# A change to a kernel

A Trainium2 kernel in raw Bass. Each change is traced through the code before it is run; then its result is given, and at the end why.

## The inputs

The reference program's inputs, by name, type and shape:

~~~text
x: float32 [64, 32, 128]
ctx_1024: float32 [64, 257, 128]
mask_Bx1xSxS2_ik1: int32 [64, 1, 32, 257]
L0_xattn_Wq: float32 [128, 128]
L0_xattn_bq: float32 [128]
L0_xattn_Wk: float32 [128, 128]
L0_xattn_bk: float32 [128]
L0_xattn_Wv: float32 [128, 128]
L0_xattn_bv: float32 [128]
L0_xattn_Wo: float32 [128, 128]
L0_xattn_bo: float32 [128]
L0_attn_Wqkv: float32 [128, 384]
L0_attn_bqkv: float32 [384]
L0_attn_W1p: float32 [128, 64]
L0_attn_W2p: float32 [128, 64]
L0_attn_plucker_scale: float32 [16]
L0_attn_Wout: float32 [128, 128]
L0_attn_bout: float32 [128]
L0_ffn_gate_w: float32 [8, 128]
L0_ffn_w13_weight: float32 [8, 512, 128]
L0_ffn_w2_weight: float32 [8, 128, 256]
L1_xattn_W_q: float32 [128, 128]
L1_xattn_b_q: float32 [128]
L1_xattn_W_k: float32 [128, 128]
L1_xattn_b_k: float32 [128]
L1_xattn_W_v: float32 [128, 128]
L1_xattn_b_v: float32 [128]
L1_xattn_W_o: float32 [128, 128]
L1_xattn_b_o: float32 [128]
L1_attn_W1: float32 [128, 384]
L1_attn_b1: float32 [384]
L1_attn_W2: float32 [128, 128]
L1_attn_b2: float32 [128]
L1_ffn_W_router: float32 [128, 8]
L1_ffn_b_router: float32 [8]
L1_ffn_W1: float32 [8, 128, 512]
L1_ffn_b1: float32 [8, 512]
L1_ffn_W2: float32 [8, 512, 128]
L1_ffn_b2: float32 [8, 128]
~~~

## The kernel

This version passes the check below. Parts that the changes do not touch are left out, as marked.

~~~python
from contextlib import ExitStack
import concourse.bass as bass
from concourse import mybir
F32 = mybir.dt.float32
I32 = mybir.dt.int32
ALU = mybir.AluOpType
ACT = mybir.ActivationFunctionType
X = mybir.AxisListType.X
B, S, SK, D = 64, 32, 257, 128
H, DH = 16, 8
GB = 4
NG = B // GB
J = 4
NGR = H // J
U = GB * NGR
KM = 256
E_N = 8
F0, F1 = 256, 512
EPS = 1e-5
BIG = 1e9
LOWEST = 3.0e38
STREAMS = 2
CONST = {}
_at = 0
for _n, _w in (("ident", 128), ("head_q", 4), ("head_qn", 4), ("quad", 4), ("fold", 32), ("causal0", 32),
               ("tril", 32), ("causal1", 32), ("order8", 128), ("order4", 32), ("tail_block", 512),
               ("jmat", 96), ("head_p", 4), ("group_p", 4), ("half", 1), ("mhalf", 1), ("eps", 1)):
    CONST[_n] = (_at, _at + _w)
    _at += _w
NCONST = _at
BCOL = {n: k for k, n in enumerate(("bq0", "bk0", "bv0", "bq1", "bk1", "bv1",
                                    "sq0", "sk0", "sv0", "sq1", "sk1", "sv1", "plucker"))}
NBCOL = len(BCOL) + 4 * E_N
BROW = {"o0": 0, "so0": 128, "o1": 256, "so1": 384, "router": 512}
NBROW = 520
def stream_steps(s):
    out = [("mask", s, 0, 0)]
    out += [("kproj", s, l, c) for l in range(2) for c in range(2)]
    out += [("vproj", s, 0, c) for c in range(4)]
    out += [("kvtail", s, 0, 0)]
    for l in range(2):
        out += [("ln", s, l, 0), ("lnT", s, l, 0), ("qproj", s, l, 0)]
        lead = 4
        for w in range(U // 2 + 3):
            if w < U // 2:
                out += [("scores", s, l, 2 * w), ("scores", s, l, 2 * w + 1)]
            if 1 <= w <= U // 2:
                out += [("ptrans", s, l, w - 1)]
            if 2 <= w <= U // 2 + 1:
                out += [("pv", s, l, w - 2)]
            if w == U // 2:
                out += [("tailT", s, l, 0)]
        out += [("tailV", s, l, 0), ("norm", s, l, 0), ("oT", s, l, 0), ("oproj", s, l, 0)]
        out += [("ln", s, l, 1), ("lnT", s, l, 1), ("qk", s, l, 0), ("vrep", s, l, 0)]
        if l == 0:
            out += [("lines", s, l, 0), ("linesT", s, l, 0), ("jlines", s, l, 0)]
        out += [("sscore", s, l, 0), ("sptrans", s, l, 0), ("spv", s, l, 0),
                ("norm", s, l, 1), ("oT", s, l, 1), ("oproj", s, l, 1)]
        out += [("ln", s, l, 2), ("lnT", s, l, 2), ("route", s, l, 0)]
        for e in range(E_N + 1):
            if e < E_N:
                out += [("up", s, l, e)]
            if e:
                out += [("down", s, l, e - 1)]
        if l == 1:
            out += [("wT", s, l, 0), ("wb2", s, l, 0)]
    out += [("store", s, 0, 0)]
    return out
FILLS = ("kproj", "vproj", "kvtail", "lnT", "qproj", "scores", "ptrans", "tailT", "oT", "oproj", "qk", "vrep",
         "lines", "linesT", "jlines", "sscore", "sptrans", "route", "up", "down", "wT", "wb2")
STEP_TIME = {"mask": 0.1, "kproj": 0.85, "vproj": 0.85, "kvtail": 0.4, "ln": 1.2, "lnT": 0.8, "qproj": 1.4,
             "scores": 0.45, "ptrans": 0.25, "pv": 0.45, "tailT": 0.6, "tailV": 0.5, "norm": 1.0, "oT": 1.0,
             "oproj": 0.8, "qk": 1.8, "vrep": 0.9, "lines": 3.0, "linesT": 1.0, "jlines": 1.0, "sscore": 4.0,
             "sptrans": 1.2, "spv": 0.9, "route": 3.0, "up": 0.9, "down": 0.3, "wT": 0.6, "wb2": 0.4, "store": 0.1}
LAG = 22.0
def build_order():
    timed = []
    for s in range(STREAMS):
        t = s * LAG
        for k, step in enumerate(stream_steps(s)):
            timed.append((t, s, k, step))
            t += STEP_TIME[step[0]]
    return [step for _, _, _, step in sorted(timed)]
WCOL = {}
_at = 0
for _n, _w in (("q0", 128), ("k0", 128), ("q1", 128), ("k1", 128), ("v01", 256), ("o0", 128), ("o1", 128),
# ... lines 87 to 90 left out
WSQ = _at
SETUP_LOADS = 5
EXPERT_LOADS = 4
def perceiver(nc, x_d, ctx_d, mask_d, wsq_d, w13_d, w2a_d, w1_d, w2b_d, const_d, bcol_d, brow_d, b2_d, out_d):
    order = build_order()
# ... lines 96 to 98 left out
    before = {}
    last = [None] * ring
    fills = [step for step in order if step[0] in FILLS]
    for n, step in enumerate(fills):
        bank_of[step] = n % ring
        before[step] = last[n % ring]
        last[n % ring] = step
    with ExitStack() as ctx:
        def sb(name, shape, dt=F32):
            return ctx.enter_context(nc.sbuf_tensor(name, shape, dt))
        def each(name, shape, dt=F32):
            return [sb(f"{name}{s}", shape, dt) for s in range(STREAMS)]
        def sem(name):
            return ctx.enter_context(nc.semaphore(name))
        def sems(name):
            return [sem(f"{name}{s}") for s in range(STREAMS)]
        bank = [ctx.enter_context(nc.psum_tensor(f"bank{k}", [128, 512], F32)) for k in range(ring)]
        attn_out = [ctx.enter_context(nc.psum_tensor(f"attn_out{s}", [128, 512], F32)) for s in range(STREAMS)]
        cst = sb("cst", [128, NCONST])
        bcol = sb("bcol", [128, NBCOL])
        brow = sb("brow", [128, NBROW])
# ... lines 120 to 126 left out
        def c(name, rows=128):
            a, b = CONST[name]
            return cst[0:rows, a:b]
        def w(name):
            a, b = WCOL[name]
            return wsq[:, a:b]
        def bc(name, rows=128):
            return bcol[0:rows, BCOL[name]:BCOL[name] + 1]
        ident = c("ident")
# ... lines 136 to 143 left out
        KT = each("KT", [128, 2, GB, SK])
        V = each("V", [128, 2 * GB, 2, 128])
# ... lines 146 to 151 left out
        xn = each("xn", [128, D])
        xnT = each("xnT", [128, D])
        qs = each("qs", [128, 256])
        BQ = each("BQ", [128, GB, J, S])
        P = each("P", [128, U, SK])
        def over_weights(s, k, rows, *shape):
            names = "a b c"[:2 * len(shape) - 1]
            sizes = dict(zip(names.split(), shape))
            return (P[s][0:rows, :, :].rearrange("p u k -> p (u k)")[:, 512 * k:512 * k + 512]
                    .rearrange(f"p ({names}) -> p {names}", **sizes))
        xnR = [over_weights(s, 0, 128, GB, NGR, S) for s in range(STREAMS)]
        KB = [over_weights(s, 1, 128, GB, NGR, S) for s in range(STREAMS)]
        VB = [over_weights(s, 2, 128, GB, NGR, 32) for s in range(STREAMS)]
        sS = [over_weights(s, 3, 128, U, S) for s in range(STREAMS)]
        sP = [over_weights(s, 4, 128, U, S) for s in range(STREAMS)]
        LQ = [over_weights(s, 5, 96, GB, J, S) for s in range(STREAMS)]
        LK = [over_weights(s, 6, 96, GB, NGR, S) for s in range(STREAMS)]
# ... lines 169 to 173 left out
        PT = each("PT", [128, 2, 512])
        tT = each("tT", [U, 128])
        On = each("On", [128, 512])
        OT = each("OT", [128, 128])
# ... lines 178 to 186 left out
        sc = each("sc", [128, E_N])
        sc2 = each("sc2", [128, E_N])
        col = each("col", [128, 4])
# ... lines 190 to 194 left out
        HT = PT
# ... lines 196 to 200 left out
        kT_done, v_done, kvtail_done, vtail_done = sems("kT_done"), sems("v_done"), sems("kvtail_done"), sems("vtail_done")
        stats_done, mean_done, eps_done, rstd_done = sems("stats_done"), sems("mean_done"), sems("eps_done"), sems("rstd_done")
        xn_done, xnT_done, xnR_done = sems("xn_done"), sems("xnT_done"), sems("xnR_done")
        q_done, qk_done, bq_done, kb_done, vb_done = sems("q_done"), sems("qk_done"), sems("bq_done"), sems("kb_done"), sems("vb_done")
        max_done, exp_done = sems("max_done"), sems("exp_done")
        pt_act, pt_vec, pv_done, tail_done = sems("pt_act"), sems("pt_vec"), sems("pv_done"), sems("tail_done")
        attn_done, rsum_done, wsel_done, on_done, oT_done = (
            sems("attn_done"), sems("rsum_done"), sems("wsel_done"), sems("on_done"), sems("oT_done"))
# ... lines 209 to 211 left out
        soft, sexp_done, spt_done = sems("softmax_step"), sems("sexp_done"), sems("spt_done")
        route_step, gate_exp, comb_done, comT_done = sems("route_step"), sems("gate_exp"), sems("comb_done"), sems("comT_done")
# ... lines 214 to 216 left out
        def at(i, l, n, k):
            return i * (2 * n) + (l * n + k)
        def wait(eng, semaphore, value):
            if not (isinstance(value, int) and value <= 0):
                eng.wait_ge(semaphore, value)
        def fill_count(step):
            n = fills.index(step)
            return n // ring + 1, (len(fills) - 1 - n % ring) // ring + 1
        def wait_full(eng, i, step):
            k, n = fill_count(step)
            eng.wait_ge(bank_full[bank_of[step]], i * n + k)
        def read(step):
            kind, s, l, m = step
            return {
                "kproj": (kT_done[s], 4, 2 * l + m + 1), "vproj": (v_done[s], 4, m + 1),
                "kvtail": (kvtail_done[s], 3, 3), "lnT": (xnT_done[s], 6, 3 * l + m + 1),
                "qproj": (q_done[s], 2, l + 1),
                "scores": (max_done[s], 2 * U, m + 1) if l == 0 else (exp_done[s], 2 * U, U + m + 1),
                "ptrans": (pt_act[s] if m % 2 else pt_vec[s], U // 2, l * U // 4 + m // 2 + 1),
                "tailT": (tail_done[s], 2, l + 1), "oT": (oT_done[s], 4, 2 * l + m + 1),
                "oproj": (x_done[s], 21, 10 * l + m + 1), "qk": (qk_done[s], 2, l + 1),
                "vrep": (vb_done[s], 2, l + 1), "lines": (p4_done[s], 1, 1), "linesT": (lT_done[s], 1, 1),
                "jlines": (lq_done[s], 2, 2), "sscore": (soft[s], 7, 1 + 3 * l),
                "sptrans": (spt_done[s], 2, l + 1), "route": (route_step[s], ROUTE_N, 1 + l * ROUTE_0),
                "up": ((h_vec[s], 12, m + 1) if l == 0 else (h_act[s], 4, m // 2 + 1) if m % 2 else
                       (h_vec[s], 12, 8 + m // 2 + 1)),
                "down": (x_done[s], 21, 10 * l + 3 + m), "wT": (comT_done[s], 1, 1), "wb2": (x_done[s], 21, 21),
            }[kind]
        def pt_ready(i, s, l, m):
            semaphore, n, k = read(("ptrans", s, l, m))
            return semaphore, i * n + k
        def wait_empty(eng, i, step):
            if before[step] is not None:
                semaphore, n, k = read(before[step])
                eng.wait_ge(semaphore, i * n + k)
            else:
                semaphore, n, k = read(last[bank_of[step]])
                wait(eng, semaphore, i * n)
        @block.sync
        def _(sp):
            for dst, src in ((cst[:, :], const_d), (bcol[:, :], bcol_d), (brow[:, :], brow_d), (wsq[:, :], wsq_d),
                             (b2[:, :], b2_d)):
                sp.dma_start(dst, src).then_inc(constants_in, 16)
            def load(i):
                for s in range(STREAMS):
                    wait(sp, xpb_done[s], i * 4)
                    sp.dma_start(xin[s][:, :], x_d[i * STREAMS + s]).then_inc(x_in[s], 16)
                    wait(sp, kvtail_done[s], i * 3)
                    wait(sp, v_done[s], i * 4)
                    wait(sp, kT_done[s], i * 4)
                    sp.dma_start(ctxT[s][:, :], ctx_d[i * STREAMS + s]).then_inc(ctx_in[s], 16)
                    wait(sp, max_done[s], i * (2 * U) - U)
                    for j in range(J):
                        sp.dma_start(maskb[s][32 * j:32 * j + 32, :, :],
                                     mask_d[i * STREAMS + s].rearrange("b q k -> q b k")).then_inc(mask_in[s], 16)
            load(0)
            for dst, src in ((w13[:, :, :], w13_d), (w2a[:, :, :, :], w2a_d), (w1[:, :, :], w1_d),
                             (w2b[:, :, :, :], w2b_d)):
                sp.dma_start(dst, src).then_inc(experts_in, 16)
            def store(i):
                for s in range(STREAMS):
                    sp.wait_ge(x_done[s], i * 21 + 21)
                    sp.dma_start(out_d[i * STREAMS + s], xs[s][:, :]).then_inc(x_out[s], 16)
            with sp.Fori(1, turns) as i:
                load(i)
                store(i - 1)
            store(turns - 1)
            for s in range(STREAMS):
                sp.wait_ge(x_out[s], turns * 16)
        @block.gpsimd
        def _(pool):
            pool.wait_ge(constants_in, 16 * SETUP_LOADS)
            nc.gpsimd.tensor_scalar(jscaled[:, :], c("jmat", 96), bc("plucker", 96), None,
                                    ALU.mult).then_inc(jscaled_done, 1)
            def taken():
                pool.sem_inc(pool_took, 1)
            def turn(i):
                for kind, s, l, m in order:
                    if kind == "mask":
                        pool.wait_ge(mask_in[s], i * 64 + 64)
                        taken()
                        nc.gpsimd.tensor_scalar(mbias[s], maskb[s][:, :, :], 0, BIG, ALU.is_equal,
                                                ALU.mult).then_inc(mask_bias[s], 1)
                    elif kind == "ln":
                        pool.wait_ge(mean_done[s], at(i, l, 3, m + 1))
                        nc.gpsimd.tensor_tensor(veps[s][:, :], mv[s][:, 1:2], c("eps"), ALU.add).then_inc(eps_done[s], 1)
                        pool.wait_ge(eps_done[s], at(i, l, 3, m + 1))
                        nc.gpsimd.tensor_tensor(rstd[s][:, :], veps[s][:, :], c("mhalf"),
                                                ALU.pow).then_inc(rstd_done[s], 1)
                        if m < 2:
                            src = xin[s] if (l, m) == (0, 0) else xs[s]
                            row = BROW[("o" if m == 0 else "so") + str(l)]
                            nc.gpsimd.tensor_tensor(xpb[s][:, :], src[:, :], brow[:, row:row + D],
                                                    ALU.add).then_inc(xpb_done[s], 1)
                    elif kind == "lnT" and m == 1:
                        pool.wait_ge(xnT_done[s], at(i, l, 3, 2))
                        taken()
                        nc.gpsimd.tensor_copy(xnR[s][:, :, :, :],
                                              xnT[s][:, :].rearrange("p (b s) -> p b s", b=GB).unsqueeze(2)
                                              .broadcast_to((128, GB, NGR, S))).then_inc(xnR_done[s], 1)
                    elif kind == "lines":
                        pool.wait_ge(p4_done[s], i + 1)
                        nc.gpsimd.tensor_tensor(pa[s][:, :], p4[s][:, 0, :], p4[s][:, 1, :],
                                                ALU.mult).then_inc(lines_step[s], 1)
                        nc.gpsimd.tensor_tensor(pb[s][:, :], p4[s][:, 2, :], p4[s][:, 3, :],
                                                ALU.mult).then_inc(lines_step[s], 1)
                        pool.wait_ge(lines_step[s], i * 6 + 2)
                        nc.gpsimd.tensor_tensor(ln6[s][:, :], pa[s][:, :], pb[s][:, :],
                                                ALU.subtract).then_inc(lines_step[s], 1)
                        pool.wait_ge(lines_step[s], i * 6 + 3)
                        nc.gpsimd.tensor_tensor(lsq[s][:, :], ln6[s][:, :], ln6[s][:, :],
                                                ALU.mult).then_inc(lines_step[s], 1)
                        pool.wait_ge(lss_done[s], i + 1)
                        nc.gpsimd.tensor_tensor(lnn[s][:, :], lss[s][:, :], c("half").broadcast_to((128, H)),
                                                ALU.pow).then_inc(lines_step[s], 1)
                        pool.wait_ge(lrn_done[s], i * 2 + 2)
                        nc.gpsimd.tensor_tensor(pa[s][:, :].rearrange("p (h c) -> p h c", c=6),
                                                ln6[s][:, :].rearrange("p (h c) -> p h c", c=6),
                                                lrn[s][:, :].unsqueeze(2).broadcast_to((128, H, 6)),
                                                ALU.mult).then_inc(lines_step[s], 1)
            turn(0)
            with pool.Fori(1, turns) as i:
                turn(i)
        @block.tensor
        def _(pe):
            pe.wait_ge(constants_in, 16 * SETUP_LOADS)
            pe.wait_ge(jscaled_done, 1)
            def turn(i):
                for step in order:
# ... lines 346 to 366 left out
                    elif kind == "lnT":
                        pe.wait_ge(xn_done[s], at(i, l, 3, m + 1))
                        nc.tensor.transpose(ps[:, 0:128], xn[s][:, :], ident).then_inc(full, 1)
                    elif kind == "qproj":
                        pe.wait_ge(xnT_done[s], at(i, l, 3, 1))
                        nc.tensor.matmul(ps[:, 0:128], w(f"q{l}"), xnT[s][:, :], start=True,
                                         stop=True).then_inc(full, 1)
                    elif kind == "scores":
                        b, g = divmod(m, NGR)
                        if m == 0:
                            pe.wait_ge(bq_done[s], at(i, l, 2, 1))
                            pe.wait_ge(kT_done[s], i * 4 + 4)
                            pe.wait_ge(kvtail_done[s], i * 3 + 3)
                        a = 32 * g
                        nc.tensor.matmul(ps[:, 0:SK], BQ[s][a:a + 32, b, :, :], KT[s][a:a + 32, l, b, :],
                                         start=True, stop=True).then_inc(full, 1)
                    elif kind == "ptrans":
                        pe.wait_ge(exp_done[s], at(i, l, U, 2 * m + 2))
# ... lines 385 to 435 left out
                    elif kind == "linesT":
                        pe.wait_ge(lines_step[s], i * 6 + 6)
                        nc.tensor.transpose(ps[0:96, 0:128], pa[s][:, :], ident).then_inc(full, 1)
                    elif kind == "jlines":
                        pe.wait_ge(lT_done[s], i + 1)
                        nc.tensor.matmul(ps[0:96, 0:128], jscaled[:, :], lT[s][:, :], start=True,
                                         stop=True).then_inc(full, 1)
                    elif kind == "sscore":
                        pe.wait_ge(bq_done[s], at(i, l, 2, 2))
                        pe.wait_ge(kb_done[s], at(i, l, 1, 1))
                        if l == 0:
                            pe.wait_ge(lq_done[s], i * 2 + 2)
# ... lines 448 to 468 left out
                    elif kind == "route":
                        pe.wait_ge(xnT_done[s], at(i, l, 3, 3))
                        nc.tensor.matmul(ps[:, 0:E_N], xnT[s][:, :], w(f"gate{l}"), start=True,
                                         stop=True).then_inc(full, 1)
                    elif kind == "up":
                        if isinstance(i, int) and m == 0:
                            pe.wait_ge(experts_in, 16 * EXPERT_LOADS)
                        wt = w13 if l == 0 else w1
                        for k in range(4):
# ... lines 478 to 482 left out
                        semaphore, n, k = read(("up", s, l, m))
# ... lines 484 to 499 left out
        def _(act):
            act.wait_ge(constants_in, 16 * SETUP_LOADS)
            def turn(i):
                for step in order:
# ... lines 504 to 506 left out
                    if kind == "kproj":
                        wait_full(act, i, step)
                        nc.scalar.activation(KT[s][:, l, 2 * m:2 * m + 2, 0:KM],
                                             ps[:, :].rearrange("p (b k) -> p b k", b=2), ACT.Identity,
                                             bias=bc(f"bk{l}")).then_inc(kT_done[s], 1)
                    elif kind == "lnT":
                        wait_full(act, i, step)
                        nc.scalar.copy(xnT[s][:, :], ps[:, 0:128]).then_inc(xnT_done[s], 1)
                    elif kind == "qproj":
                        wait_full(act, i, step)
                        nc.scalar.activation(qs[s][:, 0:128], ps[:, 0:128], ACT.Identity,
                                             bias=bc(f"bq{l}")).then_inc(q_done[s], 1)
                    elif kind == "scores":
                        act.wait_ge(max_done[s], at(i, l, U, m + 1))
                        if l == 0:
                            nc.scalar.activation(P[s][:, m, :], P[s][:, m, :], ACT.Exp, bias=nmax[s][:, m:m + 1],
# ... lines 523 to 583 left out
        def _(dve):
            dve.wait_ge(constants_in, 16 * SETUP_LOADS)
            def taken():
                dve.sem_inc(dve_took, 1)
            def ranks(i, s, start, src, n, const):
                a = src.unsqueeze(1).broadcast_to((128, n, n))
                b = src.unsqueeze(2).broadcast_to((128, n, n))
                cm = cmp8[s][:, 0:n, :, 0:n]
                nc.vector.tensor_tensor(cm[:, :, 0, :], a, b, ALU.is_ge)
                nc.vector.tensor_tensor(cm[:, :, 1, :], a, b, ALU.is_gt).then_inc(route_step[s], 1)
                dve.wait_ge(route_step[s], start + 1)
                nc.vector.tensor_tensor(cm, cm, c(const).rearrange("p (e a f) -> p e a f", e=n, a=2),
                                        ALU.mult).then_inc(route_step[s], 1)
                dve.wait_ge(route_step[s], start + 2)
                nc.vector.tensor_reduce(rank[s][:, 0:n], cm, mybir.AxisListType.XY, ALU.add).then_inc(route_step[s], 1)
                dve.wait_ge(route_step[s], start + 3)
            def turn(i):
                for step in order:
# ... lines 602 to 636 left out
                    elif kind == "lnT":
                        src = xin[s] if (l, m) == (0, 0) else xs[s]
                        dve.wait_ge(rstd_done[s], at(i, l, 3, m + 1))
                        nc.vector.tensor_scalar(xn[s][:, :], src[:, :], mv[s][:, 0:1], rstd[s][:, 0:1], ALU.subtract,
                                                ALU.mult).then_inc(xn_done[s], 1)
                    elif kind == "qproj" or kind == "qk":
                        cross = kind == "qproj"
                        dve.wait_ge(*((q_done[s], at(i, l, 1, 1)) if cross else (qk_done[s], at(i, l, 1, 1))))
                        hq = c("head_qn" if cross and l == 0 else "head_q")
                        nc.vector.tensor_tensor(
                            BQ[s][:, :, :, :],
                            qs[s][:, 0:128].rearrange("p (b s) -> p b s", b=GB).unsqueeze(2).broadcast_to((128, GB, J, S)),
                            hq.unsqueeze(1).unsqueeze(3).broadcast_to((128, GB, J, S)),
                            ALU.mult).then_inc(bq_done[s], 1)
                        if not cross:
                            nc.vector.tensor_tensor(
                                KB[s][:, :, :, :],
                                qs[s][:, 128:256].rearrange("p (b s) -> p b s", b=GB).unsqueeze(2)
                                .broadcast_to((128, GB, NGR, S)),
                                c("quad").unsqueeze(1).unsqueeze(3).broadcast_to((128, GB, NGR, S)),
                                ALU.mult).then_inc(kb_done[s], 1)
                    elif kind == "scores":
                        wait_full(dve, i, step)
                        if l == 0:
# ... lines 661 to 695 left out
                    elif kind == "oproj":
                        wait_full(dve, i, step)
                        dve.wait_ge(xpb_done[s], at(i, l, 2, m + 1))
                        if (l, m) == (0, 0):
                            wait(dve, x_out[s], i * 16)
                        nc.vector.tensor_tensor(xs[s][:, :], ps[:, 0:128], xpb[s][:, :], ALU.add).then_inc(x_done[s], 1)
                    elif kind == "vrep":
                        wait_full(dve, i, step)
                        nc.vector.tensor_tensor(VB[s][:, :, :, :], ps[:, :].rearrange("p (b g f) -> p b g f", b=GB, g=NGR),
                                                c("quad").unsqueeze(1).unsqueeze(3).broadcast_to((128, GB, NGR, 32)),
                                                ALU.mult).then_inc(vb_done[s], 1)
                    elif kind == "lines":
                        dve.wait_ge(lines_step[s], i * 6 + 4)
                        nc.vector.tensor_reduce(lss[s][:, :], lsq[s][:, :].rearrange("p (h c) -> p h c", c=6), X,
                                                ALU.add).then_inc(lss_done[s], 1)
                        dve.wait_ge(lines_step[s], i * 6 + 5)
                        nc.vector.tensor_scalar(lnn[s][:, :], lnn[s][:, :], 1e-12, None, ALU.max).then_inc(lrn_done[s], 1)
                        dve.wait_ge(lrn_done[s], i * 2 + 1)
                        nc.vector.reciprocal(lrn[s][:, :], lnn[s][:, :]).then_inc(lrn_done[s], 1)
# ... lines 715 to 751 left out
                    elif kind == "route":
                        wait_full(dve, i, step)
                        base = i * ROUTE_N + l * ROUTE_0
                        if l == 0:
                            nc.vector.tensor_reduce(col[s][:, 0:1], ps[:, 0:E_N], X, ALU.max,
                                                    negate=True).then_inc(route_step[s], 1)
                            dve.wait_ge(gate_exp[s], at(i, l, 1, 1))
                            nc.vector.tensor_reduce(col[s][:, 1:2], sc2[s][:, :], X, ALU.add).then_inc(route_step[s], 1)
                            dve.wait_ge(route_step[s], base + 2)
                            nc.vector.reciprocal(col[s][:, 2:3], col[s][:, 1:2]).then_inc(route_step[s], 1)
                            dve.wait_ge(route_step[s], base + 3)
                            nc.vector.tensor_scalar(sc[s][:, :], sc2[s][:, :], col[s][:, 2:3], None,
                                                    ALU.mult).then_inc(route_step[s], 1)
                            dve.wait_ge(route_step[s], base + 4)
                            nc.vector.tensor_reduce(gs[s][:, :], sc[s][:, :].rearrange("p (g e) -> p g e", e=2), X,
                                                    ALU.max).then_inc(route_step[s], 1)
# ... lines 768 to 772 left out
                            nc.vector.tensor_tensor(sc[s][:, :].rearrange("p (g e) -> p g e", e=2),
                                                    sc[s][:, :].rearrange("p (g e) -> p g e", e=2),
                                                    gs[s][:, :].unsqueeze(2).broadcast_to((128, 4, 2)),
                                                    ALU.mult).then_inc(route_step[s], 1)
                            dve.wait_ge(route_step[s], base + 10)
                            ranks(i, s, base + 10, sc[s][:, :], E_N, "order8")
                            nxt = base + 13
                            weights = sc[s]
                        else:
                            nc.vector.tensor_tensor(sc[s][:, :], ps[:, 0:E_N],
                                                    brow[:, BROW["router"]:BROW["router"] + E_N],
                                                    ALU.add).then_inc(route_step[s], 1)
                            dve.wait_ge(route_step[s], base + 1)
                            nc.vector.tensor_reduce(col[s][:, 0:1], sc[s][:, :], X, ALU.max,
                                                    negate=True).then_inc(route_step[s], 1)
                            ranks(i, s, base + 2, sc[s][:, :], E_N, "order8")
                            dve.wait_ge(gate_exp[s], at(i, l, 1, 1))
                            nxt = base + 5
                            weights = sc2[s]
# ... lines 792 to 837 left out
ROUTE_0, ROUTE_N = 17, 17 + 9
def constants():
    import numpy as np
    k = np.zeros((128, NCONST), np.float32)
    p = np.arange(128)
    def put(name, value):
        a, b = CONST[name]
        value = np.asarray(value, np.float32)
        k[0:value.shape[0], a:b] = value.reshape(value.shape[0], -1)
    put("ident", np.eye(128))
    own = ((p % 32)[:, None] // DH == np.arange(J)) / np.sqrt(np.float32(DH))
    put("head_q", own)
    put("head_qn", -own)
    put("quad", p[:, None] // 32 == np.arange(4))
    put("fold", p[:, None] % 32 == np.arange(32))
    tril = (np.arange(S)[None, :] <= (p % 32)[:, None]).astype(np.float32)
# ... lines 854 to 870 left out
def kernel(**inputs):
# ... lines 872 to 895 left out
    brow = np.broadcast_to(np.concatenate([a["L0_xattn_bo"], a["L0_attn_bout"], a["L1_xattn_b_o"], a["L1_attn_b2"],
                                           a["L1_ffn_b_router"]])[None, :], (128, NBROW))
# ... lines 898 to 912 left out
    aps = [nc.dram_tensor(f"{n}_in", v.shape, mybir.dt.from_np(v.dtype), kind="ExternalInput").ap() for n, v in arrays.items()]
    out = nc.dram_tensor("out", (NG, GB * S, D), F32, kind="ExternalOutput").ap()
# ... lines 915 to 918 left out
~~~

## The check

Each version is built for the chip and then run in the instruction-level simulator with its race detector on. The run must end, and the outputs must be finite and agree with the reference within bounds. A version can fail by a data race, a semaphore race, a deadlock, NaN or inf, wrong values, a read of memory that it has not written, or a refusal by the build. The simulator fills memory that was never written with NaN and refuses most reads of bytes that still belong to an earlier tile.

## Change 1, to the kernel above

~~~diff
--- before.py
+++ after.py
@@ -22,7 +22,7 @@
 STREAMS = 2
 CONST = {}
 _at = 0
-for _n, _w in (("ident", 128), ("head_q", 4), ("head_qn", 4), ("quad", 4), ("fold", 32), ("causal0", 32),
+for _n, _w in (("ident", 128), ("head_q", 4), ("head_x0", 16), ("head_x1", 16), ("quad", 4), ("fold", 32), ("causal0", 32),
                ("tril", 32), ("causal1", 32), ("order8", 128), ("order4", 32), ("tail_block", 512),
                ("jmat", 96), ("head_p", 4), ("group_p", 4), ("half", 1), ("mhalf", 1), ("eps", 1)):
     CONST[_n] = (_at, _at + _w)
@@ -33,54 +33,128 @@
 NBCOL = len(BCOL) + 4 * E_N
 BROW = {"o0": 0, "so0": 128, "o1": 256, "so1": 384, "router": 512}
 NBROW = 520
+def step_parts(kind, l, m):
+    return {
+        "mask": (("pool", 1.9), ("dve", 1.2)), "kproj": (("pe", .86), ("act", .6)), "vproj": (("pe", .86), ("dve", .65)),
+        "kvtail": (("pe", .4), ("dve", 1.7)), "ln": (("dve", .4), ("pool", 1.1)),
+        "lnT": (("dve", .3), ("pe", .11), ("act", .2 if m != 1 else .8)),
+        "qproj": (("pe", .22), ("act", .3)), "bq": (("pool", .95),), "scores": (("pe", .43), ("dve", .42), ("act", .5)),
+        "ptrans": (("pe", .43), ("act", .5) if m % 2 else ("dve", .65)), "pv": (("pe", .86),),
+        "tailT": (("pe", .11), ("act", .2)), "tailV": (("pe", .86),),
+        "norm": (("dve", .95 if m == 0 else 1.6),), "oT": (("pe", .43), ("act", .3)),
+        "oproj": (("pe", .22), ("dve", .25)), "qk": (("pe", .43), ("act", .55), ("dve", 1.3)),
+        "vrep": (("pe", .86), ("dve", .65)), "lines": (("pe", .65), ("act", .4), ("pool", 1.5)),
+        "linesN": (("dve", .2), ("pool", 3.0)), "linesU": (("dve", .3), ("pool", .35)),
+        "linesT": (("pe", .11), ("act", .2), ("dve", .65)), "jlines": (("pe", .22), ("dve", .65)),
+        "sscore": (("pe", .86 * (2 - l)), ("dve", 1.9 + .6 * l), ("act", .55)), "sptrans": (("pe", .43), ("act", .5)),
+        "spv": (("pe", .86),), "route": (("pe", .11), ("dve", .2), ("act", .1)), "pick": (("dve", 2.0 - l),),
+        "up": ((("pe", .86), ("act", .4), ("dve", .8)) if l == 0 else
+               (("pe", .86), ("act", 1.0)) if m % 2 else (("pe", .86), ("dve", 1.05))),
+        "down": (("pe", .43 * (l + 1)), ("dve", .3)), "wT": (("pe", .11), ("act", .2)),
+        "wb2": (("pe", .22), ("dve", .25)),
+    }[kind]
 def stream_steps(s):
-    out = [("mask", s, 0, 0)]
-    out += [("kproj", s, l, c) for l in range(2) for c in range(2)]
-    out += [("vproj", s, 0, c) for c in range(4)]
-    out += [("kvtail", s, 0, 0)]
+    needs = {}
+    def add(step, *after):
+        needs[(step[0], s, *step[1:])] = [(x[0], s, *x[1:]) for x in after]
+    add(("mask", 0, 0))
+    last = None
     for l in range(2):
-        out += [("ln", s, l, 0), ("lnT", s, l, 0), ("qproj", s, l, 0)]
-        lead = 4
-        for w in range(U // 2 + 3):
-            if w < U // 2:
-                out += [("scores", s, l, 2 * w), ("scores", s, l, 2 * w + 1)]
-            if 1 <= w <= U // 2:
-                out += [("ptrans", s, l, w - 1)]
-            if 2 <= w <= U // 2 + 1:
-                out += [("pv", s, l, w - 2)]
-            if w == U // 2:
-                out += [("tailT", s, l, 0)]
-        out += [("tailV", s, l, 0), ("norm", s, l, 0), ("oT", s, l, 0), ("oproj", s, l, 0)]
-        out += [("ln", s, l, 1), ("lnT", s, l, 1), ("qk", s, l, 0), ("vrep", s, l, 0)]
+        for m in range(2):
+            add(("kproj", l, m), *([last] if last else []))
+            last = ("kproj", l, m)
+    for m in range(4):
+        add(("vproj", 0, m), *([("vproj", 0, m - 1)] if m else []))
+    add(("kvtail", 0, 0))
+    for l in range(2):
+        add(("ln", l, 0), *([("down", 0, E_N - 1)] if l else []))
+        add(("lnT", l, 0), ("ln", l, 0))
+        add(("qproj", l, 0), ("lnT", l, 0))
+        for b in range(GB):
+            add(("bq", l, b), ("bq", l, b - 1) if b else ("qproj", l, 0),
+                *([("scores", l, NGR * (b - 1) - 1)] if b > 1 else []))
+        for u in range(U):
+            add(("scores", l, u), ("bq", l, u // NGR), *([("scores", l, u - 1)] if u else
+                                    [("kproj", l, 1), ("kvtail", 0, 0), ("mask", 0, 0)]))
+        for w in range(U // 2):
+            add(("ptrans", l, w), ("scores", l, 2 * w + 1), *([("ptrans", l, w - 1)] if w else []),
+                *([("pv", l, w - 2)] if w > 1 else []))
+            add(("pv", l, w), ("ptrans", l, w), *([("pv", l, w - 1)] if w else [("vproj", 0, 3)]))
+        add(("tailT", l, 0), ("scores", l, U - 1))
+        add(("tailV", l, 0), ("tailT", l, 0), ("pv", l, U // 2 - 1))
+        for m in range(2):
+            add(("norm", l, m), ("tailV", l, 0) if m == 0 else ("spv", l, 0))
+            add(("oT", l, m), ("norm", l, m))
+            add(("oproj", l, m), ("oT", l, m))
+            add(("ln", l, m + 1), ("oproj", l, m))
+            add(("lnT", l, m + 1), ("ln", l, m + 1))
+        add(("qk", l, 0), ("lnT", l, 1))
+        add(("vrep", l, 0), ("lnT", l, 1))
         if l == 0:
-            out += [("lines", s, l, 0), ("linesT", s, l, 0), ("jlines", s, l, 0)]
-        out += [("sscore", s, l, 0), ("sptrans", s, l, 0), ("spv", s, l, 0),
-                ("norm", s, l, 1), ("oT", s, l, 1), ("oproj", s, l, 1)]
-        out += [("ln", s, l, 2), ("lnT", s, l, 2), ("route", s, l, 0)]
-        for e in range(E_N + 1):
-            if e < E_N:
-                out += [("up", s, l, e)]
-            if e:
-                out += [("down", s, l, e - 1)]
-        if l == 1:
-            out += [("wT", s, l, 0), ("wb2", s, l, 0)]
-    out += [("store", s, 0, 0)]
-    return out
+            for step, before in (("lines", "lnT"), ("linesN", "lines"), ("linesU", "linesN"), ("linesT", "linesU"),
+                                 ("jlines", "linesT")):
+                add((step, 0, 0), (before, 0, 1 if before == "lnT" else 0))
+        add(("sscore", l, 0), ("qk", l, 0), *([("jlines", 0, 0)] if l == 0 else []))
+        add(("sptrans", l, 0), ("sscore", l, 0))
+        add(("spv", l, 0), ("sptrans", l, 0), ("vrep", l, 0))
+        add(("route", l, 0), ("lnT", l, 2))
+        add(("pick", l, 0), ("route", l, 0))
+        for e in range(E_N):
+            add(("up", l, e), *([("up", l, e - 1)] if e else [("lnT", l, 2)]), *([("down", l, e - 2)] if e > 1 else []))
+            add(("down", l, e), ("up", l, e), *([("down", l, e - 1)] if e else [("pick", l, 0)]))
+    add(("wT", 1, 0), ("pick", 1, 0))
+    add(("wb2", 1, 0), ("wT", 1, 0), ("down", 1, E_N - 1))
+    return needs
 FILLS = ("kproj", "vproj", "kvtail", "lnT", "qproj", "scores", "ptrans", "tailT", "oT", "oproj", "qk", "vrep",
          "lines", "linesT", "jlines", "sscore", "sptrans", "route", "up", "down", "wT", "wb2")
-STEP_TIME = {"mask": 0.1, "kproj": 0.85, "vproj": 0.85, "kvtail": 0.4, "ln": 1.2, "lnT": 0.8, "qproj": 1.4,
-             "scores": 0.45, "ptrans": 0.25, "pv": 0.45, "tailT": 0.6, "tailV": 0.5, "norm": 1.0, "oT": 1.0,
-             "oproj": 0.8, "qk": 1.8, "vrep": 0.9, "lines": 3.0, "linesT": 1.0, "jlines": 1.0, "sscore": 4.0,
-             "sptrans": 1.2, "spv": 0.9, "route": 3.0, "up": 0.9, "down": 0.3, "wT": 0.6, "wb2": 0.4, "store": 0.1}
-LAG = 22.0
+LAG = 5.0
+HOP = 0.08
 def build_order():
-    timed = []
+    needs = {}
     for s in range(STREAMS):
-        t = s * LAG
-        for k, step in enumerate(stream_steps(s)):
-            timed.append((t, s, k, step))
-            t += STEP_TIME[step[0]]
-    return [step for _, _, _, step in sorted(timed)]
+        needs |= stream_steps(s)
+    took = {x: sum(t + HOP for _, t in step_parts(x[0], x[2], x[3])) for x in needs}
+    behind = {}
+    follow = {x: [] for x in needs}
+    for x, before in needs.items():
+        for y in before:
+            follow[y].append(x)
+    def chain(x):
+        if x not in behind:
+            behind[x] = took[x] + max((chain(y) for y in follow[x]), default=0.0)
+        return behind[x]
+    free_from = {"pe": 0.0, "dve": 0.0, "act": 0.0, "pool": 0.0}
+    ends, read, order = {}, [], []
+    while len(order) < len(needs):
+        best = None
+        for x, before in needs.items():
+            if x in ends or any(y not in ends for y in before):
+                continue
+            t = max([ends[y] for y in before], default=0.0)
+            parts = step_parts(x[0], x[2], x[3])
+            start = max(t, free_from[parts[0][0]])
+            if parts[0][0] != "pe" and "pe" in dict(parts):
+                start = max(start + parts[0][1], free_from["pe"])
+            if x[0] in FILLS and len(read) >= 8 - STREAMS:
+                start = max(start, read[-(8 - STREAMS)])
+            late = max(start, free_from["pe"])
+            key = (late - free_from["pe"] > SLACK and late, -(chain(x) - LAG * x[1]), x[1], late)
+            if best is None or key < best[0]:
+                best = (key, x, t)
+        _, x, t = best
+        for engine, dur in step_parts(x[0], x[2], x[3]):
+            t = max(t, free_from[engine])
+            if engine == "pe" and x[0] in FILLS and len(read) >= 8 - STREAMS:
+                t = max(t, read[-(8 - STREAMS)])
+            t += dur
+            free_from[engine] = t
+            t += HOP
+        ends[x] = t
+        if x[0] in FILLS:
+            read.append(t)
+        order.append(x)
+    return order
+SLACK = 0.1
 WCOL = {}
 _at = 0
 for _n, _w in (("q0", 128), ("k0", 128), ("q1", 128), ("k1", 128), ("v01", 256), ("o0", 128), ("o1", 128),
@@ -152,7 +226,8 @@
         xn = each("xn", [128, D])
         xnT = each("xnT", [128, D])
         qs = each("qs", [128, 256])
-        BQ = each("BQ", [128, GB, J, S])
+        BX = each("BX", [128, 2, H, S])
+        BQ = [t[:, 0, :, :].rearrange("p (b j) s -> p b j s", b=GB) for t in BX]
         P = each("P", [128, U, SK])
         def over_weights(s, k, rows, *shape):
             names = "a b c"[:2 * len(shape) - 1]
@@ -202,6 +277,7 @@
         stats_done, mean_done, eps_done, rstd_done = sems("stats_done"), sems("mean_done"), sems("eps_done"), sems("rstd_done")
         xn_done, xnT_done, xnR_done = sems("xn_done"), sems("xnT_done"), sems("xnR_done")
         q_done, qk_done, bq_done, kb_done, vb_done = sems("q_done"), sems("qk_done"), sems("bq_done"), sems("kb_done"), sems("vb_done")
+        bx_done = sems("bx_done")
         max_done, exp_done = sems("max_done"), sems("exp_done")
         pt_act, pt_vec, pv_done, tail_done = sems("pt_act"), sems("pt_vec"), sems("pv_done"), sems("tail_done")
         attn_done, rsum_done, wsel_done, on_done, oT_done = (
@@ -229,7 +305,7 @@
             kind, s, l, m = step
             return {
                 "kproj": (kT_done[s], 4, 2 * l + m + 1), "vproj": (v_done[s], 4, m + 1),
-                "kvtail": (kvtail_done[s], 3, 3), "lnT": (xnT_done[s], 6, 3 * l + m + 1),
+                "kvtail": (kvtail_done[s], 3, 3), "lnT": (xnT_done[s], 6, 3 * l + m + 1) if m != 1 else (xnR_done[s], 2, l + 1),
                 "qproj": (q_done[s], 2, l + 1),
                 "scores": (max_done[s], 2 * U, m + 1) if l == 0 else (exp_done[s], 2 * U, U + m + 1),
                 "ptrans": (pt_act[s] if m % 2 else pt_vec[s], U // 2, l * U // 4 + m // 2 + 1),
@@ -237,7 +313,7 @@
                 "oproj": (x_done[s], 21, 10 * l + m + 1), "qk": (qk_done[s], 2, l + 1),
                 "vrep": (vb_done[s], 2, l + 1), "lines": (p4_done[s], 1, 1), "linesT": (lT_done[s], 1, 1),
                 "jlines": (lq_done[s], 2, 2), "sscore": (soft[s], 7, 1 + 3 * l),
-                "sptrans": (spt_done[s], 2, l + 1), "route": (route_step[s], ROUTE_N, 1 + l * ROUTE_0),
+                "sptrans": (spt_done[s], 2, l + 1), "route": (gate_exp[s], 2, l + 1),
                 "up": ((h_vec[s], 12, m + 1) if l == 0 else (h_act[s], 4, m // 2 + 1) if m % 2 else
                        (h_vec[s], 12, 8 + m // 2 + 1)),
                 "down": (x_done[s], 21, 10 * l + 3 + m), "wT": (comT_done[s], 1, 1), "wb2": (x_done[s], 21, 21),
@@ -251,7 +327,7 @@
                 eng.wait_ge(semaphore, i * n + k)
             else:
                 semaphore, n, k = read(last[bank_of[step]])
-                wait(eng, semaphore, i * n)
+                wait(eng, semaphore, i * n - (n - k))
         @block.sync
         def _(sp):
             for dst, src in ((cst[:, :], const_d), (bcol[:, :], bcol_d), (brow[:, :], brow_d), (wsq[:, :], wsq_d),
@@ -308,12 +384,13 @@
                             row = BROW[("o" if m == 0 else "so") + str(l)]
                             nc.gpsimd.tensor_tensor(xpb[s][:, :], src[:, :], brow[:, row:row + D],
                                                     ALU.add).then_inc(xpb_done[s], 1)
-                    elif kind == "lnT" and m == 1:
-                        pool.wait_ge(xnT_done[s], at(i, l, 3, 2))
-                        taken()
-                        nc.gpsimd.tensor_copy(xnR[s][:, :, :, :],
-                                              xnT[s][:, :].rearrange("p (b s) -> p b s", b=GB).unsqueeze(2)
-                                              .broadcast_to((128, GB, NGR, S))).then_inc(xnR_done[s], 1)
+                    elif kind == "bq":
+                        pool.wait_ge(q_done[s], at(i, l, 1, 1))
+                        if m > 1:
+                            pool.wait_ge(max_done[s], at(i, l, U, NGR * (m - 1)))
+                        nc.gpsimd.tensor_tensor(
+                            BX[s][:, m % 2, :, :], qs[s][:, 32 * m:32 * m + 32].unsqueeze(1).broadcast_to((128, H, S)),
+                            c(f"head_x{l}").unsqueeze(2).broadcast_to((128, H, S)), ALU.mult).then_inc(bx_done[s], 1)
                     elif kind == "lines":
                         pool.wait_ge(p4_done[s], i + 1)
                         nc.gpsimd.tensor_tensor(pa[s][:, :], p4[s][:, 0, :], p4[s][:, 1, :],
@@ -326,9 +403,11 @@
                         pool.wait_ge(lines_step[s], i * 6 + 3)
                         nc.gpsimd.tensor_tensor(lsq[s][:, :], ln6[s][:, :], ln6[s][:, :],
                                                 ALU.mult).then_inc(lines_step[s], 1)
+                    elif kind == "linesN":
                         pool.wait_ge(lss_done[s], i + 1)
                         nc.gpsimd.tensor_tensor(lnn[s][:, :], lss[s][:, :], c("half").broadcast_to((128, H)),
                                                 ALU.pow).then_inc(lines_step[s], 1)
+                    elif kind == "linesU":
                         pool.wait_ge(lrn_done[s], i * 2 + 2)
                         nc.gpsimd.tensor_tensor(pa[s][:, :].rearrange("p (h c) -> p h c", c=6),
                                                 ln6[s][:, :].rearrange("p (h c) -> p h c", c=6),
@@ -374,11 +453,11 @@
                     elif kind == "scores":
                         b, g = divmod(m, NGR)
                         if m == 0:
-                            pe.wait_ge(bq_done[s], at(i, l, 2, 1))
-                            pe.wait_ge(kT_done[s], i * 4 + 4)
+                            pe.wait_ge(kT_done[s], i * 4 + 2 * l + 2)
                             pe.wait_ge(kvtail_done[s], i * 3 + 3)
-                        a = 32 * g
-                        nc.tensor.matmul(ps[:, 0:SK], BQ[s][a:a + 32, b, :, :], KT[s][a:a + 32, l, b, :],
+                        if g == 0:
+                            pe.wait_ge(bx_done[s], at(i, l, GB, b + 1))
+                        nc.tensor.matmul(ps[:, 0:SK], BX[s][:, b % 2, J * g:J * g + J, :], KT[s][:, l, b, :],
                                          start=True, stop=True).then_inc(full, 1)
                     elif kind == "ptrans":
                         pe.wait_ge(exp_done[s], at(i, l, U, 2 * m + 2))
@@ -441,7 +520,7 @@
                         nc.tensor.matmul(ps[0:96, 0:128], jscaled[:, :], lT[s][:, :], start=True,
                                          stop=True).then_inc(full, 1)
                     elif kind == "sscore":
-                        pe.wait_ge(bq_done[s], at(i, l, 2, 2))
+                        pe.wait_ge(bq_done[s], at(i, l, 1, 1))
                         pe.wait_ge(kb_done[s], at(i, l, 1, 1))
                         if l == 0:
                             pe.wait_ge(lq_done[s], i * 2 + 2)
@@ -512,6 +591,9 @@
                     elif kind == "lnT":
                         wait_full(act, i, step)
                         nc.scalar.copy(xnT[s][:, :], ps[:, 0:128]).then_inc(xnT_done[s], 1)
+                        if m == 1:
+                            nc.scalar.copy(xnR[s], ps[:, 0:128].rearrange("p (b s) -> p b s", b=GB).unsqueeze(2)
+                                           .broadcast_to((128, GB, NGR, S))).then_inc(xnR_done[s], 1)
                     elif kind == "qproj":
                         wait_full(act, i, step)
                         nc.scalar.activation(qs[s][:, 0:128], ps[:, 0:128], ACT.Identity,
@@ -639,22 +721,19 @@
                         dve.wait_ge(rstd_done[s], at(i, l, 3, m + 1))
                         nc.vector.tensor_scalar(xn[s][:, :], src[:, :], mv[s][:, 0:1], rstd[s][:, 0:1], ALU.subtract,
                                                 ALU.mult).then_inc(xn_done[s], 1)
-                    elif kind == "qproj" or kind == "qk":
-                        cross = kind == "qproj"
-                        dve.wait_ge(*((q_done[s], at(i, l, 1, 1)) if cross else (qk_done[s], at(i, l, 1, 1))))
-                        hq = c("head_qn" if cross and l == 0 else "head_q")
+                    elif kind == "qk":
+                        dve.wait_ge(qk_done[s], at(i, l, 1, 1))
                         nc.vector.tensor_tensor(
-                            BQ[s][:, :, :, :],
+                            BQ[s],
                             qs[s][:, 0:128].rearrange("p (b s) -> p b s", b=GB).unsqueeze(2).broadcast_to((128, GB, J, S)),
-                            hq.unsqueeze(1).unsqueeze(3).broadcast_to((128, GB, J, S)),
+                            c("head_q").unsqueeze(1).unsqueeze(3).broadcast_to((128, GB, J, S)),
                             ALU.mult).then_inc(bq_done[s], 1)
-                        if not cross:
-                            nc.vector.tensor_tensor(
-                                KB[s][:, :, :, :],
-                                qs[s][:, 128:256].rearrange("p (b s) -> p b s", b=GB).unsqueeze(2)
-                                .broadcast_to((128, GB, NGR, S)),
-                                c("quad").unsqueeze(1).unsqueeze(3).broadcast_to((128, GB, NGR, S)),
-                                ALU.mult).then_inc(kb_done[s], 1)
+                        nc.vector.tensor_tensor(
+                            KB[s],
+                            qs[s][:, 128:256].rearrange("p (b s) -> p b s", b=GB).unsqueeze(2)
+                            .broadcast_to((128, GB, NGR, S)),
+                            c("quad").unsqueeze(1).unsqueeze(3).broadcast_to((128, GB, NGR, S)),
+                            ALU.mult).then_inc(kb_done[s], 1)
                     elif kind == "scores":
                         wait_full(dve, i, step)
                         if l == 0:
@@ -704,10 +783,11 @@
                         nc.vector.tensor_tensor(VB[s][:, :, :, :], ps[:, :].rearrange("p (b g f) -> p b g f", b=GB, g=NGR),
                                                 c("quad").unsqueeze(1).unsqueeze(3).broadcast_to((128, GB, NGR, 32)),
                                                 ALU.mult).then_inc(vb_done[s], 1)
-                    elif kind == "lines":
+                    elif kind == "linesN":
                         dve.wait_ge(lines_step[s], i * 6 + 4)
                         nc.vector.tensor_reduce(lss[s][:, :], lsq[s][:, :].rearrange("p (h c) -> p h c", c=6), X,
                                                 ALU.add).then_inc(lss_done[s], 1)
+                    elif kind == "linesU":
                         dve.wait_ge(lines_step[s], i * 6 + 5)
                         nc.vector.tensor_scalar(lnn[s][:, :], lnn[s][:, :], 1e-12, None, ALU.max).then_inc(lrn_done[s], 1)
                         dve.wait_ge(lrn_done[s], i * 2 + 1)
@@ -755,6 +835,16 @@
                         if l == 0:
                             nc.vector.tensor_reduce(col[s][:, 0:1], ps[:, 0:E_N], X, ALU.max,
                                                     negate=True).then_inc(route_step[s], 1)
+                        else:
+                            nc.vector.tensor_tensor(sc[s][:, :], ps[:, 0:E_N],
+                                                    brow[:, BROW["router"]:BROW["router"] + E_N],
+                                                    ALU.add).then_inc(route_step[s], 1)
+                            dve.wait_ge(route_step[s], base + 1)
+                            nc.vector.tensor_reduce(col[s][:, 0:1], sc[s][:, :], X, ALU.max,
+                                                    negate=True).then_inc(route_step[s], 1)
+                    elif kind == "pick":
+                        base = i * ROUTE_N + l * ROUTE_0
+                        if l == 0:
                             dve.wait_ge(gate_exp[s], at(i, l, 1, 1))
                             nc.vector.tensor_reduce(col[s][:, 1:2], sc2[s][:, :], X, ALU.add).then_inc(route_step[s], 1)
                             dve.wait_ge(route_step[s], base + 2)
@@ -779,12 +869,6 @@
                             nxt = base + 13
                             weights = sc[s]
                         else:
-                            nc.vector.tensor_tensor(sc[s][:, :], ps[:, 0:E_N],
-                                                    brow[:, BROW["router"]:BROW["router"] + E_N],
-                                                    ALU.add).then_inc(route_step[s], 1)
-                            dve.wait_ge(route_step[s], base + 1)
-                            nc.vector.tensor_reduce(col[s][:, 0:1], sc[s][:, :], X, ALU.max,
-                                                    negate=True).then_inc(route_step[s], 1)
                             ranks(i, s, base + 2, sc[s][:, :], E_N, "order8")
                             dve.wait_ge(gate_exp[s], at(i, l, 1, 1))
                             nxt = base + 5
@@ -847,7 +931,9 @@
     put("ident", np.eye(128))
     own = ((p % 32)[:, None] // DH == np.arange(J)) / np.sqrt(np.float32(DH))
     put("head_q", own)
-    put("head_qn", -own)
+    whole = (p[:, None] // DH == np.arange(H)) / np.sqrt(np.float32(DH))
+    put("head_x0", -whole)
+    put("head_x1", whole)
     put("quad", p[:, None] // 32 == np.arange(4))
     put("fold", p[:, None] % 32 == np.arange(32))
     tril = (np.arange(S)[None, :] <= (p % 32)[:, None]).astype(np.float32)
~~~

### Trace

**Step 1. Hunks in order.**
- CONST: `head_qn` (4) becomes `head_x0`, `head_x1` (16 each), so 28 more columns of `cst`.
- `stream_steps` becomes a dependency graph and `build_order` a greedy list scheduler. New kinds are `bq`, `linesN`, `linesU`, `pick`; `store` is gone.
- `BX` is [128, 2, 16, 32]; `BQ` is a view of its slot 0. New semaphore pair `bx_done`.
- `read`: `lnT` m=1 now uses `xnR_done`, `route` uses `gate_exp`. `wait_empty` uses `i * n - (n - k)`.
- Pool: the `xnR` copy and its `taken()` go, `bq` comes in, `lines` is cut in three.
- PE: scores contract over 128 rows; the `bq_done` count changes. ACT: writes `xnR` from PSUM. DVE: `qproj` goes, `linesN`/`linesU`/`pick` are split off.
- `constants` fills the two new masks.

**Step 2. Masks and shapes.** `whole` is `p // 8 == h`, 128 x 16. `BX[s][:, b % 2, J * g:J * g + J, :]` gives 128 stationary columns for heads 4g to 4g+3; other heads' rows are exact zeros. `KT[s][:, l, b, :]` has N=257, within a 512-column bank. The sign for l=0 is kept by `put("head_x0", -whole)`. The product equals the old 32-row one.

**Step 3. Does `bq` overwrite a `BX` slot still being read?** For m=2, l=0, i=0 Pool waits `max_done` at NGR*(m-1) = 4, so scores 0 to 3 (batch 0, slot 0) are finished. For m=3 the value is 8, covering batch 1, slot 1. For m=0, 1 the `q_done` wait follows the PE `qproj`, and PE matmuls finish in program order, so earlier scores and `sscore` reads are over. `bx_done` counts i*8 + l*4 + b + 1, matching eight increments a turn. Closed.

**Step 4. `bq_done` and `BQ`.** One increment per layer now: `at(i, l, 1, 1)` is 1, 2 in turn 0 and 15, 16 in turn 7 (at i=7). DVE writes slot 0 in `qk`, after scores through the `oproj`, `ln`, `lnT` chain. Closed by that data chain.

**Step 5. `xnR` on ACT.** It reads `ps` and writes the `P` overlay; `xnT` is copied first on the same FIFO. Releasing the bank at `xnR_done` (2 a turn, l+1) covers both reads. Earlier `P` readers on PE precede the `lnT` transpose. Whether anything waits on `pool_took`, which loses increments, is in left-out lines.

**Step 6. `wait_empty`.** With i=0 the value is k-n, at most 0, and is skipped. With i=1 it is k, the last user's read in turn 0. For `route`, `gate_exp` comes after the DVE reads: at l=1 the `sc` and `col` steps precede the exponential. Closed on the printed counts.

**Step 7. `lines` split.** Pool gives `lines_step` 4, DVE `lss_done`, Pool 5, DVE `lrn_done` 2, Pool 6. The graph keeps that sequence, so no engine waits on its own later step.

**Step 8. `kproj` against `kvtail`, `vproj`.** They lost their mutual order. Both `kproj` 0 and `kvtail` are ready at 0, and the former has the longer chain (2 x 1.62 before scores 0, against 2.26), so it still goes first. `vproj` leads into `pv`, a shorter chain than the sixteen scores. A `ctx_in` wait placed at the first `kproj` would still come first; the line itself is left out.

**Step 9. `route` against `up`.** In the old order `route` came before every `up`. The new graph has `add(("route", l, 0), ("lnT", l, 2))` and `up` 0 also after `("lnT", l, 2)`, with no edge between them. Which one does the scheduler take first?
Costs with HOP at l=0: `up` .86+.4+.8+.24 = 2.30; `route` .41+.24 = .65; `pick` 2.08; `down` .73+.16 = .89.
Chain of `up` 0: `up` 0, `up` 1, `up` 2 and on, so 4.60 before `up` 2.
Chain of `route`: `route`, `pick`, `down` 0, `up` 2, so 3.62 before `up` 2.
Both then share the same tail. Both begin on PE, are fills, and become ready at the same moment, so `late` is equal and the greater chain wins: `up` 0 goes first.
At l=1: `up` 0 + `up` 1 = 2.07 + 2.02 = 4.09, against .65 + 1.08 + 1.32 = 3.05. Again `up` 0 is first.

**Step 10. Does `up` itself wait for `xnT`?** The PE wait for the third norm stands in `route`: `pe.wait_ge(xnT_done[s], at(i, l, 3, 3))`. The `up` branch opens with `if isinstance(i, int) and m == 0:` / `pe.wait_ge(experts_in, 16 * EXPERT_LOADS)`, then `wt = ...`, then `for k in range(4):`. No `xnT_done` wait is printed before the loop, and the diff adds none. The loop body is left out; the printed head puts its waits before the loop, so the branch apparently relied on `route`.

**Step 11. Could another wait order it?** The PE `lnT` transpose waits only on `xn_done`. After it, ACT waits for the bank and runs `nc.scalar.copy(xnT[s][:, :], ps[:, 0:128])`. `up` 0's `wait_empty` concerns the bank's user of six fills earlier (ring, by the scheduler's 8 - STREAMS), not the `lnT` just issued, unless five other-stream fills fall between. A PE wait on a later ACT step of the other stream could order a given instance by chance. There are four such places a turn (two streams, two layers), and nothing in the graph forces cover at each. PE program order after the transpose says nothing of ACT's copy; the Trainium skill's overview says engines run in parallel and meet only through semaphores.

So `up` 0 can read `xnT[s]` as the moving or stationary operand while ACT overwrites it. The old bytes are `lnT` m=1's, hence written and finite: an unordered read and write, not a read of unwritten memory.

**Step 12. Remaining splits.** `pick` waits `gate_exp` and `route_step` base+2 before use, and at l=1 `ranks` starts at base+2 as before; `down` 0 follows `pick`. `wT` follows `pick`. `tailT` may now move relative to `ptrans`; its wait is left out. SBUF grows by 4 KiB plus 112 bytes per partition, total not formable.

**Step 13. Weighing.** The new counts and buffer slots hold. The strongest fault is the lost order `route` before `up`: the scheduler arithmetic places `up` 0 first in both layers, leaving the `xnT` read without its wait. The race detector would be expected to meet this before any comparison of values. The doubt is the left-out loop body and chance cover by another wait. The forecast is a data race on `xnT`.

Verdict before the run: it fails with a data race (chance of passing: 17 in 100).

### Result

The version failed with a data race.

~~~text
RaceCondition: Single-core race (core 0)
WRITE(xnT0) without proper synchronization with prior op READ(xnT0) which is PE instruction #266, but this WRITE is only synchronized with PE instructions through #258.
Prior Instruction I-915 :  PE Matmult out=[dt.float32@bank5_set+384:[[512, 128], [1, 128]]] in=[dt.float32@xnT0_set:[[128, 128], [1, 128]], dt.float32@w13_set+384:[[4096, 128], [1, 128]]] start_tensor_calc=True stop_tensor_calc=True tile_size=(128, 128) tile_position=(0, 0)  update:S[bank_full5]++1
Current Instruction I-3232 : ACT TensorCopy wait:S[bank_full3]>=16 out=[dt.float32@xnT0_set:[[128, 128], [1, 128]]] in=[dt.float32@bank3_set:[[512, 128], [1, 128]]]  update:S[xnT_done0]++1
~~~

## Trying a fix

Steps 9 to 11 found this. PE instruction #266, the `w13_set+384` matmul into bank5, is expert 0's read of `xnT0`; ACT's I-3232 is the copy it overtook, ordered only through PE #258. `up` 0 needs its own `xnT_done` wait, as `route` has.

~~~diff
--- before.py
+++ after.py
@@ -551,4 +551,6 @@
                                          stop=True).then_inc(full, 1)
                     elif kind == "up":
+                        if m == 0:
+                            pe.wait_ge(xnT_done[s], at(i, l, 3, 3))
                         if isinstance(i, int) and m == 0:
                             pe.wait_ge(experts_in, 16 * EXPERT_LOADS)
~~~

The wait makes `up` 0 follow ACT's third copy in both layers and streams; later experts follow `up` 0 on PE. The count i * 6 + l * 3 + 3 matches six increments a turn, and the copy stands earlier in the order, so no cycle arises. What remains is a fault the first one hid: layer 1, later turns, or a left-out wait on `pool_took` that counts the removed increments. A pass is more likely than not. Chance of passing: 70 in 100.

The patched version passed the check.

The run bears out that the missing order was the third-norm wait. The message shows it for stream 0 in layer 0 (`xnT0`, `w13_set`); for the other stream and layer 1 it rests on step 9's sums, and the patch puts the wait there too. The patched version was not run on a chip. The patch cures the fault. It leaves the new order as the scheduler made it and adds only the wait. That the `w13_set+384` matmul belongs to expert 0 is read from its offset; the loop body that would show it is left out. The printed lines show no second place to mend.

## Why change 1 failed

A wait on an in-order queue covers a later step only while the step that holds it comes first. Here the old `stream_steps` listed `route` before every `up`, so its wait protected the experts' reads; the new graph has no such edge. A chip could be harmed too: the Trainium skill's overview says engines run in parallel and meet only through semaphores, so the experts could take stale or half-replaced activations (not run).

The trace in hindsight. The forecast before the run was right, and steps 9 to 11 decided it. Step 9's sums recount: 2.30 twice is 4.60 and .65 + 2.08 + .89 is 3.62; at l=1, 4.09 against 3.05.

Step 10 rested on the left-out loop body of `up`, step 11 on the ring size; step 5 left `pool_took` open, step 6 took the ACT exponential's place as given, and step 12 left the `tailT` wait open. Step 12's 4 KiB holds: `BX` takes 4 KiB per partition in each stream and replaces `BQ`, which took 2 KiB, so over the two streams SBUF grows by 4 KiB plus 112 bytes; the verdict did not turn on it. The result settles step 10's doubt for the reported pair: no other wait covered the read. The chance cover of step 11 did not occur there; banks 3 and 5 suggest a single fill between them, if both belong to one trip round the ring. The patched version keeps the rest of the change and passed, so the simulator raised nothing on the other open places.

To carry over. When a hand-written step order is replaced by a dependency-driven scheduler, check for each consumer whether its wait is in its own branch or only in a step that used to come first on the same queue; then compute whether the new order still puts that step first, and if not, whether another wait covers the consumer.
